# A change to a kernel

A Trainium2 kernel in Tile for eight cores. Each change is traced through the code before it is run; then its result is given, and at the end why.

## The inputs

From the reference program:

~~~python
kernel_name = 'mk_decoder_postln_d1_seqx_r8_0b9aef'
~~~

The reference program's inputs, by name, type and shape, before any split over the cores:

~~~text
x: bfloat16 [16, 256, 128]
ctx_1024: bfloat16 [16, 1601, 128]
L0_attn_Wr: bfloat16 [128, 128]
L0_attn_Wk: bfloat16 [128, 128]
L0_attn_Wv: bfloat16 [128, 128]
L0_attn_Wo: bfloat16 [128, 128]
L0_attn_decay: bfloat16 [128]
L0_attn_ln_w: bfloat16 [128]
L0_xattn_Wq: bfloat16 [128, 1024]
L0_xattn_bq: bfloat16 [1024]
L0_xattn_Wk: bfloat16 [128, 1024]
L0_xattn_bk: bfloat16 [1024]
L0_xattn_Wv: bfloat16 [128, 1024]
L0_xattn_bv: bfloat16 [1024]
L0_xattn_Wo: bfloat16 [1024, 128]
L0_xattn_bo: bfloat16 [128]
L0_ffn_Wr: bfloat16 [128, 8]
L0_ffn_W1: bfloat16 [8, 128, 512]
L0_ffn_W2: bfloat16 [8, 512, 128]
~~~

## The kernel

This version passes the check below. Parts that the changes do not touch are left out, as marked.

~~~python
import ml_dtypes
import numpy as np
from concourse import mybir
import concourse.bass as bass
AF = mybir.ActivationFunctionType
OP = mybir.AluOpType
AX = mybir.AxisListType
BF = mybir.dt.bfloat16
F32 = mybir.dt.float32
U32 = mybir.dt.uint32
I32 = mybir.dt.int32
PSUM = bass.MemoryType.PSUM
P = 128
NU = 4
NCH = 13
H = 16
E = 8
# ... lines 18 to 23 left out
def kernel(tc, ins, outs):
# ... lines 25 to 27 left out
    bf_np = np.concatenate([ident_np, np.triu(np.ones((P, P), np.float32), 1)], axis=1).astype(ml_dtypes.bfloat16)
    consts_np = np.concatenate([ident_np, np.tile(np.arange(E, dtype=np.float32)[None], (P, 1))], axis=1)
    lower_np = np.repeat((np.arange(8)[None, :] < np.arange(8)[:, None]).astype(np.float32), E, axis=1)
# ... lines 31 to 34 left out
    with ExitStack() as es:
        sb = es.enter_context(tc.tile_pool(name="sb", bufs=1))
        wk = es.enter_context(tc.tile_pool(name="wk", bufs=2))
        ep = es.enter_context(tc.tile_pool(name="ep", bufs=8))
        hp = es.enter_context(tc.tile_pool(name="hp", bufs=4))
        psS = es.enter_context(tc.tile_pool(name="psS", bufs=2, space=PSUM))
        psO = es.enter_context(tc.tile_pool(name="psO", bufs=1, space=PSUM))
        psM = es.enter_context(tc.tile_pool(name="psM", bufs=3, space=PSUM))
        pid = nc.sync.partition_id()
        cvec = sb.tile([P, 2], BF, name="cvec")
        nc.sync.dma_start(out=cvec[:, 0:1], in_=ins["L0_attn_decay"][:].rearrange("(p o) -> p o", o=1))
        wa = sb.tile([P, 4, P], BF, name="wa")
        bfc = sb.tile([P, 2 * P], BF, name="bfc")
        nc.scalar.dma_start(out=wa[:, 0, :], in_=ins["L0_attn_Wk"][:, :])
        nc.scalar.dma_start(out=wa[:, 1, :], in_=ins["L0_attn_Wv"][:, :])
        nc.scalar.dma_start(out=wa[:, 2, :], in_=ins["L0_attn_Wr"][:, :])
        nc.scalar.dma_start(out=bfc[:], in_=bf_d[:, :])
        pid = nc.sync.partition_id()
        xs = sb.tile([P, NU, P], BF, name="xs")
# ... lines 54 to 60 stand in the diff
            t = sb.tile([P, NCH, P], BF, name=f"cn{b}")
            nc.gpsimd.memset(t[64:128, 12, :], 0.0)
            cn.append(t)
        def load_ctx(b):
            nc.sync.dma_start(
                out=cn[b][:, 0:12, :],
                in_=ins["ctx_1024"][bass.ds(pid + 8 * b, 1), 0:1536, :].rearrange("o (p j) d -> p (o j) d", j=12),
            )
            nc.sync.dma_start(
                out=cn[b][0:65, 12, :],
                in_=ins["ctx_1024"][bass.ds(pid + 8 * b, 1), 1536:1601, :].rearrange("o p d -> p (o d)"),
# ... lines 72 to 78 left out
        wr = sb.tile([P, E], BF, name="wr")
        consts = sb.tile([P, P + E], F32, name="consts")
        lower = sb.tile([P, 64], F32, name="lower")
        w1 = sb.tile([P, E, 512], BF, name="w1")
        w2 = sb.tile([P, E, 4, P], BF, name="w2")
        load_x(0)
        nc.sync.dma_start(out=wa[:, 3, :], in_=ins["L0_attn_Wo"][:, :])
        nc.sync.dma_start(out=wq[:], in_=ins["L0_xattn_Wq"][:, :])
        nc.sync.dma_start(out=wkk[:], in_=ins["L0_xattn_Wk"][:, :])
        nc.sync.dma_start(out=cvec[:, 1:2], in_=ins["L0_attn_ln_w"][:].rearrange("(p o) -> p o", o=1))
        load_ctx(0)
        with nc.allow_non_contiguous_dma(reason="bias columns"):
            nc.sync.dma_start(out=bqv[:, 0:8], in_=ins["L0_xattn_bq"][:].rearrange("(c p) -> p c", p=P))
        nc.sync.dma_start(out=wv[:], in_=ins["L0_xattn_Wv"][:, :])
# ... lines 93 to 103 left out
        identb = bfc[:, 0:P]
        ub = bfc[:, P:2 * P]
# ... lines 106 to 110 left out
        onesb = sb.tile([P, P], BF, name="onesb")
# ... lines 112 to 121 left out
        mhalf = sb.tile([P, 4], F32, name="mhalf")
        nc.gpsimd.memset(mhalf[:], -0.5)
        zf = sb.tile([P, 256], F32, name="zf")
        nc.gpsimd.memset(zf[:], 0.0)
        xT = sb.tile([P, NU * P], BF, name="xT")
        def x_turn(b):
            pt = psM.tile([P, 1024], BF, tag="m", name="pt")
            for k in range(2):
                nc.tensor.transpose(pt[:, k * P:(k + 1) * P], xs[:, 2 * b + k, :], identb)
            nc.vector.tensor_copy(xT[:, b * 256:b * 256 + 256], pt[:, 0:256])
        asum = sb.tile([P, 4], F32, name="asum")
        s4 = sb.tile([P, 4], F32, name="s4")
        hs = sb.tile([P, 8], F32, name="hs")
        wq3 = sb.tile([P, 4, P], BF, name="wq3")
        waT = sb.tile([P, 4, P], BF, name="waT")
        def tern_scale(i0, i1):
            nc.vector.tensor_reduce(out=asum[:, i0:i1], in_=wa[:, i0:i1, :], axis=AX.X, op=OP.add, apply_absolute_value=True)
            nc.vector.tensor_scalar(s4[:, i0:i1], asum[:, i0:i1], 1.0 / 128, 1e-5, OP.mult, OP.max)
            nc.vector.tensor_scalar(hs[:, i0:i1], s4[:, i0:i1], 0.5, None, OP.mult)
            nc.vector.tensor_scalar(hs[:, 4 + i0:4 + i1], s4[:, i0:i1], -0.5, None, OP.mult)
        def tern(i):
            neg = wk.tile([P, P], BF, tag="neg", name="neg")
            nc.vector.tensor_scalar(neg[:], wa[:, i, :], hs[:, 4 + i:5 + i], None, OP.is_lt)
            nc.vector.scalar_tensor_tensor(wq3[:, i, :], wa[:, i, :], hs[:, i:i + 1], neg[:], OP.is_gt, OP.subtract)
        def tern_turn(i0, i1, pool=psM, tag="m"):
            pt = pool.tile([P, 1024], BF, tag=tag, name="pt")
            for i in range(i0, i1):
                nc.tensor.transpose(pt[:, i * P:(i + 1) * P], wq3[:, i, :], identb)
            return pt
        def tern_put(pt, i0, i1):
            nc.vector.tensor_copy(waT[:, i0:i1, :].rearrange("p a b -> p (a b)"), pt[:, i0 * P:i1 * P])
        dec = sb.tile([P, 1], F32, name="dec")
        decc = sb.tile([P, 1], F32, name="decc")
        dth = sb.tile([P, 1], F32, name="dth")
        gs = sb.tile([P, 256], F32, name="gs")
        nc.vector.memset(gs[:, 0:1], 1e10)
        skv = sb.tile([P, 1], F32, name="skv")
        lnwf = sb.tile([P, 1], F32, name="lnwf")
        sobc = sb.tile([P, P], F32, name="sobc")
        def decay_th():
            nc.scalar.activation(dth[:], cvec[:, 0:1], AF.Tanh, scale=0.5)
# ... lines 163 to 204 stand in the diff
            mv = wk.tile([P, 2], F32, tag="mv", name="mv")
            nc.vector.bn_aggr(mv[:], st6[:])
            rstd = wk.tile([P, 1], F32, tag="rstd", name="rstd")
            ve = wk.tile([P, 1], F32, tag="ve", name="ve")
            nc.vector.tensor_scalar(ve[:], mv[:, 1:2], 1e-5, None, OP.add)
            nc.gpsimd.tensor_tensor(rstd[:], ve[:], mhalf[:, 0:1], OP.pow)
            if mid:
                mid()
            for d in dst:
                nc.vector.tensor_scalar(d, src, mv[:, 0:1], rstd[:], OP.subtract, OP.mult)
        x1 = [sb.tile([P, P], F32, name=f"x1_{u}") for u in range(NU)]
        x1y = [sb.tile([P, P], F32, name=f"x1y_{u}") for u in range(NU)]
        x1T = [sb.tile([P, P], BF, name=f"x1T_{u}") for u in range(NU)]
        x1bs = {}
        def attn_out(u, mid1=None, mid2=None):
            pa = psM.tile([P, 512], F32, tag="m", name="pa")
            nc.tensor.matmul(pa[:, P:P + 1], lhsT=zsq[u][:], rhs=meanb[:], start=True, stop=False)
            nc.tensor.matmul(pa[:, 0:P], lhsT=zhi[u][:], rhs=waT[:, 3, :], start=False, stop=True)
            ms = wk.tile([P, 1], F32, tag="ms", name="ms")
            nc.vector.tensor_scalar(ms[:], pa[:, P:P + 1], 1e-6, None, OP.add)
            rr = wk.tile([P, 1], F32, tag="rr", name="rr")
            nc.gpsimd.tensor_tensor(rr[:], ms[:], mhalf[:, 0:1], OP.pow)
            if mid1:
                mid1()
            t1 = wk.tile([P, P], F32, tag="t1", name="t1")
            nc.vector.scalar_tensor_tensor(t1[:], pa[:, 0:P], rr[:], sobc[:], OP.mult, OP.mult)
            t2 = wk.tile([P, P], F32, tag="t2", name="t2")
            nc.vector.tensor_tensor(t2[:], t1[:], xs[:, u, :], OP.add)
            x1b = wk.tile([P, P], BF, tag="x1b", name="x1b")
            layernorm([x1b[:], x1[u][:]], t2[:], "a", mid2)
            x1bs[u] = x1b
        def attn_turn(u):
            p2 = psM.tile([P, 1024], BF, tag="m", name="p2")
            nc.tensor.transpose(p2[:, 0:P], x1bs[u][:], identb)
            nc.vector.tensor_copy(x1T[u][:], p2[:, 0:P])
        wqT = sb.tile([P, 8, P], BF, name="wqT")
        def wq_turn():
            pt = psS.tile([P, 2048], BF, tag="sc", name="pt")
# ... lines 243 to 245 left out
        def wk_turn():
            pt = psS.tile([P, 2048], BF, tag="sc", name="pt")
# ... lines 248 to 255 left out
            pa4 = psS.tile([P, 1024], F32, tag="sc", name="pa4")
# ... lines 257 to 262 left out
        def make_A_half(c):
            pa2 = psM.tile([P, 512], F32, tag="m", name="pa2")
# ... lines 265 to 271 left out
        def make_qbias():
            pb = psM.tile([P, 512], F32, tag="m", name="pb")
# ... lines 274 to 276 left out
        cT = [sb.tile([P, NCH * P], BF, name=f"cT{b}") for b in range(2)]
        V = [[sb.tile([P, H, 65], BF, name=f"V{b}_{j}") for j in range(NCH)] for b in range(2)]
        for b in range(2):
            for j in range(NCH):
# ... lines 281 to 285 left out
        def ctx_T(b, part, eng):
            j0, j1 = ((0, 7), (7, 13))[part]
            p3 = psM.tile([P, 1024], BF, tag="m", name="p3")
            for j in range(j0, j1):
                nc.tensor.transpose(p3[:, (j - j0) * P:(j - j0 + 1) * P], cn[b][:, j, :], identb)
            if eng == "act":
                nc.scalar.copy(cT[b][:, j0 * P:j1 * P], p3[:, 0:(j1 - j0) * P])
            else:
                nc.vector.tensor_copy(cT[b][:, j0 * P:j1 * P], p3[:, 0:(j1 - j0) * P])
        def ctx_T_all(b):
            p3 = psS.tile([P, 2048], BF, tag="sc", name="p3")
            for j in range(NCH):
                nc.tensor.transpose(p3[:, j * P:(j + 1) * P], cn[b][:, j, :], identb)
            return p3
        def v_half(b, j, hh, eng, pool=None, tag="m"):
            pv2 = (pool or psM).tile([P, 512], F32, tag=tag, name="pv2")
            nc.tensor.matmul(pv2[:], lhsT=cT[b][:, j * P:(j + 1) * P], rhs=wv[:, hh * 512:(hh + 1) * 512], start=True, stop=True)
            src = pv2[:].rearrange("p (h d) -> p h d", d=64)
            dst = V[b][j][:, hh * 8:(hh + 1) * 8, 0:64]
            if eng == "act":
                nc.scalar.copy(dst, src)
            else:
                nc.vector.tensor_copy(dst, src)
        ybias = sb.tile([P, P], F32, name="ybias")
        yrow = sb.tile([1, P], F32, name="yrow")
        def make_yrow():
            pby = psM.tile([P, 512], F32, tag="m", name="pby")
            for c in range(8):
                nc.tensor.matmul(pby[0:1, 0:P], lhsT=bqv[:, 8 + c:9 + c], rhs=wo[:, c, :], start=(c == 0), stop=False)
            nc.tensor.matmul(pby[0:1, 0:P], lhsT=onesb[0:1, 0:1], rhs=bo[:], start=False, stop=True)
            nc.vector.tensor_copy(yrow[:], pby[0:1, 0:P])
        def make_ybias():
            pby = psM.tile([P, 512], F32, tag="m", name="pby")
            nc.tensor.matmul(pby[:, 0:P], lhsT=onesf[0:1, :], rhs=yrow[:], start=True, stop=True)
            nc.vector.tensor_copy(ybias[:], pby[:, 0:P])
        def x1_bias(u):
            nc.gpsimd.tensor_tensor(x1y[u][:], x1[u][:], ybias[:], OP.add)
        den = sb.tile([P, NU, H], F32, name="den")
        x2 = [sb.tile([P, P], F32, name=f"x2_{u}") for u in range(NU)]
# ... lines 325 to 331 stand in the diff
        def finish_group(u, g, po):
            osb = wk.tile([P, 260], F32, tag="osb", name="osb")
            nc.vector.tensor_copy(osb[:], po[:, 0:260])
            o4 = osb[:].rearrange("p (h d) -> p h d", d=65)
            rd = wk.tile([P, 4], F32, tag="rd", name="rd")
            nc.vector.reciprocal(rd[:], o4[:, :, 64])
            ob = wk.tile([P, 4, 64], BF, tag="ob", name="ob")
            nc.vector.tensor_tensor(ob[:], o4[:, :, 0:64], rd[:].unsqueeze(2).to_broadcast([P, 4, 64]), OP.mult)
            nc.gpsimd.tensor_copy(den[:, u, 4 * g:4 * g + 4], o4[:, :, 64])
            obs[u, g] = ob
        def turn_group(u, g):
            ob = obs.pop((u, g))
            p4 = psM.tile([P, 1024], BF, tag="m", name="p4")
            for k in range(2):
                nc.tensor.transpose(p4[:, k * P:(k + 1) * P], ob[:, 2 * k:2 * k + 2, :].rearrange("p a b -> p (a b)"), identb)
            nc.vector.tensor_copy(OTs[u][:, 2 * g:2 * g + 2, :].rearrange("p a b -> p (a b)"), p4[:, 0:2 * P])
        qTs, OTs, xTbs = {}, {}, {}
        def qgroup(u, g):
            if g == 0:
                qTs[u] = wk.tile([P, H, P], BF, tag="qT", name="qT")
            pq = psM.tile([P, 512], F32, tag="m", name="pq")
            for k in range(4):
                nc.tensor.matmul(pq[:, k * P:(k + 1) * P], lhsT=aw[:, 4 * g + k, :], rhs=x1T[u][:], start=(k == 0), stop=(k == 3))
            nc.vector.tensor_tensor(
                qTs[u][:, 4 * g:4 * g + 4, :], pq[:].rearrange("p (a b) -> p a b", a=4),
                qbias[:, 4 * g:4 * g + 4].unsqueeze(2).to_broadcast([P, 4, P]), OP.add,
            )
        pos = {}
        def scores(u, i, between):
            b = u // 2
            S = psS.tile([P, 1024], F32, tag="sc", name="S")
            bus = (2 * i, 2 * i + 1)
            for k, bu in enumerate(bus):
                g, j = divmod(bu, NCH)
# ... lines 366 to 371 left out
            Et = ep.tile([P, 1024], BF, tag="E", name="Et")
            nc.scalar.activation(Et[:], S[:], AF.Exp, scale=0.125)
            return [(u, Et, k, bu) for k, bu in enumerate(bus)]
        def av(item):
            u, Et, k, bu = item
# ... lines 377 to 390 left out
        def post(u):
            py = psM.tile([P, 512], F32, tag="m", name="py")
            for c in range(8):
                nc.tensor.matmul(py[:, 0:P], lhsT=OTs[u][:, c, :], rhs=wo[:, c, :], start=(c == 0), stop=(c == 7))
            t2 = wk.tile([P, P], F32, tag="t2", name="t2")
            nc.vector.tensor_tensor(t2[:], py[:, 0:P], x1y[u][:], OP.add)
            layernorm([x2[u][:]], t2[:], "x")
        xTfs = {}
        def x2_turn(u):
            p5 = psM.tile([P, 512], F32, tag="m", name="p5")
            nc.tensor.transpose(p5[:, 0:P], x2[u][:], identf)
            xTf = wk.tile([P, P], F32, tag="xTf", name="xTf")
            nc.vector.tensor_copy(xTf[:], p5[:, 0:P])
            xTb = wk.tile([P, P], BF, tag="xTb", name="xTb")
            nc.vector.tensor_copy(xTb[:], xTf[:])
            xTbs[u], xTfs[u] = xTb, xTf
        rts = {}
        def route(u):
            xTf = xTfs[u]
            p6 = psM.tile([P, 512], F32, tag="m", name="p6")
            nc.tensor.matmul(p6[:, 0:E], lhsT=xTf[:], rhs=wrf[:], start=True, stop=True)
            lg = wk.tile([P, E], F32, tag="lg", name="lg")
            nc.vector.tensor_copy(lg[:], p6[:, 0:E])
            m8 = wk.tile([P, E], F32, tag="m8", name="m8")
            nc.vector.max(m8[:], lg[:])
            i8 = wk.tile([P, E], U32, tag="i8", name="i8")
            nc.vector.max_index(i8[:], m8[:], lg[:])
            fi = wk.tile([P, 1], F32, tag="fi", name="fi")
            nc.vector.tensor_copy(fi[:], i8[:, 0:1])
            nc.vector.tensor_scalar(oh[u][:], iota8, fi[:], None, OP.is_equal)
            nc.vector.tensor_copy(ohb[u][:], oh[u][:])
            nm = wk.tile([P, 1], F32, tag="nm", name="nm")
            nc.vector.tensor_scalar(nm[:], m8[:, 0:1], -1.0, None, OP.mult)
            rts[u] = (lg, nm)
        def route_p(u):
            lg, nm = rts[u]
            ex = wk.tile([P, E], F32, tag="ex", name="ex")
# ... lines 428 to 440 stand in the diff
                nc.tensor.matmul(pz[:, 0:P], lhsT=hb[:, c * P:(c + 1) * P], rhs=w2[:, e, c, :], start=(c == 0), stop=(c == 3))
            if e == 0:
                nc.vector.tensor_scalar(acc[u][:], pz[:, 0:P], oh[u][:, 0:1], None, OP.mult)
            else:
                nc.vector.scalar_tensor_tensor(acc[u][:], pz[:, 0:P], oh[u][:, e:e + 1], acc[u][:], OP.mult, OP.add)
        def ffn_mm1(u, e, dst):
            w1e = w1[:, e, :].rearrange("p (f c) -> p c f", c=4)
            for c in range(4):
                nc.tensor.matmul(dst[:, c * P:(c + 1) * P], lhsT=w1e[:, c, :], rhs=xTbs[u][:], start=(c == 0), stop=(c == 3))
        hbs_ = {}
        def ffn1(u, e, eng="dve"):
            ph = psM.tile([P, 512], F32, tag="m", name="ph")
            ffn_mm1(u, e, ph[:])
            hb = wk.tile([P, 512], BF, tag="hb", name="hb")
            if eng == "act":
                nc.scalar.activation(hb[:], ph[:], AF.Relu)
            else:
                nc.vector.tensor_scalar(hb[:], ph[:], 0.0, None, OP.max)
# ... lines 459 to 464 stand in the diff
                ph = psS.tile([P, 1024], F32, tag="sc", name="ph")
                for k in range(2):
                    ffn_mm1(u, 2 * e2 + k, ph[:, k * 512:(k + 1) * 512])
                for k in range(2):
                    hb = hp.tile([P, 512], BF, tag="hbt", name="hbt")
                    if k == 0:
                        nc.scalar.activation(hb[:], ph[:, 0:512], AF.Relu)
                    else:
                        nc.vector.tensor_scalar(hb[:], ph[:, 512:1024], 0.0, None, OP.max)
                    hbs.append(hb)
                if e2 > first:
                    for k in range(2):
                        e = 2 * e2 - 2 + k
# ... lines 478 to 486 stand in the diff
            nc.tensor.matmul(p8[:, E:E + 1], lhsT=onesb[:], rhs=bads[b][:], start=True, stop=False)
            for k in range(2):
                nc.tensor.matmul(p8[:, 0:E], lhsT=onesb[:], rhs=ohb[2 * b + k][:], start=False, stop=(k == 1))
            nc.vector.tensor_copy(cnt[:], p8[:, 0:E + 1])
            return cnt
        bads = [sb.tile([P, 1], BF, name=f"bads{b}") for b in range(2)]
        def check_range(b):
            d2 = den[:, 2 * b:2 * b + 2, :].rearrange("p a b -> p (a b)")
            okh = wk.tile([P, 2 * H], F32, tag="okh", name="okh")
            nc.vector.tensor_scalar(okh[:], d2, DEN_MAX, None, OP.is_le)
            okb = wk.tile([P, 2 * H], F32, tag="okb", name="okb")
            oks = wk.tile([P, 1], F32, tag="oks", name="oks")
            nc.vector.scalar_tensor_tensor(okb[:], d2, DEN_MIN, okh[:], OP.is_ge, OP.mult, accum_out=oks[:])
            nc.vector.tensor_scalar(bads[b][:], oks[:], -1.0, 2.0 * H, OP.mult, OP.add)
        def send_counts(b, cnt):
            with tc.collective(replica_groups=GROUPS, shared_outs=[allc[b][:]], sems=1) as cc:
                (rs,) = cc.sems
                cc.remote_dma_broadcast_einops(allc[b][:], cnt[:], remote_sem=rs, repeat="R p f -> S p R f")
# ... lines 505 to 533 stand in the diff
                cc.remote_dma_broadcast_einops(every[b][:], mine[b][:].rearrange("p u d -> p (u d)"), remote_sem=rs2, repeat="R p f -> S p R f")
# ... lines 535 to 549 stand in the diff
            tern_scale(0, 3)
            x_turn(0)
            for i in range(3):
                tern(i)
            spin(2)
            wq_turn()
            pt = tern_turn(0, 3)
            nc.vector.scalar_tensor_tensor(skv[:], s4[:, 0:1], 0.5, s4[:, 1:2], OP.mult, OP.mult)
            decay0()
# ... lines 559 to 603 stand in the diff
        at(24, lambda: ctx_T(1, 1, "dve"))
        for i, (j, hh) in enumerate(halves):
            at(26 + i * 34 // (2 * NCH), lambda i=i, j=j, hh=hh: v_half(1, j, hh, "act" if i % 3 == 0 else "dve"))
        at(25, make_yrow)
        at(27, make_ybias)
# ... lines 609 to 616 stand in the diff
        at(41, lambda: attn_turn(3))
        for u in range(2, 4):
            at(44, lambda u=u: x1_bias(u))
# ... lines 620 to 642 stand in the diff
            if todo:
                todo.pop(0)()
        def av_one(step):
            u, Et, k, bu = pend[0]
            av(pend.pop(0))
            g, j = divmod(bu, NCH)
            if j == NCH - 1:
                at(step + 3, lambda: turn_group(u, g))
                if g == 3 and u < 3:
                    after_unit(u, step)
            return j == NCH - 1
        with tc.manual_schedule(engines={ENG.PE, ENG.Activation}):
            for step in range(26 * NU):
                todo += fills.pop(step, [])
                pend += scores(step // 26, step % 26, fill_one)
                n = max(0, len(pend) - 4)
                if n == 0:
                    fill_one()
                for _ in range(min(n, 4)):
                    last = av_one(step)
                    fill_one()
                    if last:
                        break
                while len(todo) > 1:
                    fill_one()
            step = 26 * NU
            while pend:
                av_one(step)
# ... lines 671 to 695 stand in the diff
            nc.vector.tensor_reduce(out=flg[:, b:b + 1], in_=allc[b][:, :, E], axis=AX.X, op=OP.add)
        flgi = sb.tile([P, 1], I32, name="flgi")
        nc.vector.tensor_tensor(flgi[:], flg[:, 0:1], flg[:, 1:2], OP.add)
        def attention_max(u):
            b = u // 2
            for g in range(4):
                qgroup(u, g)
            Ob = sb.tile([P, H, 64], BF, tag="Obm", name="Ob")
            with tc.For_i(0, H, 1) as h:
                qh = wk.tile([P, P], BF, tag="qh", name="qh")
                nc.vector.tensor_copy(qh[:], qTs[u][:, bass.ds(h, 1), :].rearrange("p a b -> p (a b)"))
                m2 = wk.tile([P, 2], F32, tag="m2m", name="m2")
                Ss = []
                for k in range(2):
                    S = psS.tile([P, 1024], F32, tag="sc", name="S")
# ... lines 711 to 714 left out
                    nc.vector.tensor_reduce(out=m2[:, k:k + 1], in_=S[:, 0:w], axis=AX.X, op=OP.max)
                    Ss.append((S, w))
                nm = wk.tile([P, 1], F32, tag="nmm", name="nm")
                nc.vector.tensor_tensor(nm[:], m2[:, 0:1], m2[:, 1:2], OP.max)
                nc.vector.tensor_scalar(nm[:], nm[:], -0.125, None, OP.mult)
                Em = cn[0][:].rearrange("p a b -> p (a b)")
                nc.vector.memset(Em[:, LK:NCH * P], 0.0)
                for k, (S, w) in enumerate(Ss):
                    nc.scalar.activation(Em[:, k * 1024:k * 1024 + w], S[:, 0:w], AF.Exp, bias=nm[:], scale=0.125)
                ET = cn[1][:].rearrange("p a b -> p (a b)")
                for j0, j1 in ((0, 7), (7, 13)):
                    p3 = psM.tile([P, 1024], BF, tag="m", name="p3")
                    for j in range(j0, j1):
                        nc.tensor.transpose(p3[:, (j - j0) * P:(j - j0 + 1) * P], Em[:, j * P:(j + 1) * P], identb)
                    nc.vector.tensor_copy(ET[:, j0 * P:j1 * P], p3[:, 0:(j1 - j0) * P])
                po = psO.tile([P, 512], F32, tag="o", name="po")
                for j in range(NCH):
                    vh = wk.tile([P, 65], BF, tag="vhm", name="vh")
                    nc.vector.tensor_copy(vh[:], V[b][j][:, bass.ds(h, 1), :].rearrange("p a b -> p (a b)"))
                    nc.tensor.matmul(po[:, 0:65], lhsT=ET[:, j * P:(j + 1) * P], rhs=vh[:], start=(j == 0), stop=(j == NCH - 1))
                rd = wk.tile([P, 1], F32, tag="rdm", name="rd")
                nc.vector.reciprocal(rd[:], po[:, 64:65])
                nc.vector.tensor_scalar(Ob[:, bass.ds(h, 1), :].rearrange("p a b -> p (a b)"), po[:, 0:64], rd[:], None, OP.mult)
            OTs[u] = wk.tile([P, 8, P], BF, tag="OT", name="OT")
            p4 = psM.tile([P, 1024], BF, tag="m", name="p4")
            for k in range(8):
                nc.tensor.transpose(p4[:, k * P:(k + 1) * P], Ob[:, 2 * k:2 * k + 2, :].rearrange("p a b -> p (a b)"), identb)
            nc.vector.tensor_copy(OTs[u][:].rearrange("p a b -> p (a b)"), p4[:])
        outside = nc.values_load(flgi[0:1, 0:1], min_val=0, max_val=1 << 20)
        with tc.If(outside > 0):
            for u in range(NU):
                attention_max(u)
                post(u)
# ... lines 748 to 759 stand in the diff
~~~

## The check

Each version is built for the chip and then run in the instruction-level simulator with its race detector on. The run must end, and the outputs must be finite and agree with the reference within bounds. A version can fail by a data race, a semaphore race, a deadlock, NaN or inf, wrong values, a read of memory that it has not written, or a refusal by the build. The simulator fills memory that was never written with NaN and refuses most reads of bytes that still belong to an earlier tile. Tile gives a tile its slot at its first write; tiles of one tag take their slots in the order in which the code first writes them, while other ready work may be reordered; a deadlock over slots is found when the kernel is built. The race detector takes semaphore waits and drains, with what follows from them, as order. Queue order serves between TensorE's matmuls and transposes, except in the row-tile case below; on another engine it does not order a compute instruction's write after an earlier compute instruction's read, whatever the distance. It also counts as data races, when nothing orders them, two engines on one PSUM bank and 32-partition quadrant, reads included; two matmuls from different row tiles of one tiling mode into one bank and quadrant; and two Pool instructions in which different Q7 cores both read or both write the same 16 partitions, the cores being counted from each operand's start partition. A wait on an engine's compute instruction covers its earlier compute instructions. Most reads of SBUF or PSUM bytes last written under another tensor's name are refused, padding included.

## Change 1, to the kernel above

~~~diff
--- before.py
+++ after.py
@@ -54,7 +54,7 @@
         def load_x(b):
             nc.sync.dma_start(
                 out=xs[:, 2 * b:2 * b + 2, :],
-                in_=ins["x"][bass.ds(pid + 8 * b, 1), :, :].rearrange("o (u p) d -> p (o u) d", p=P),
+                in_=ins["x"][bass.ds(pid + 8 * b, 1), :, :].rearrange("o (p u) d -> p (o u) d", p=P),
             )
         cn = []
         for b in range(2):
@@ -163,42 +163,44 @@
         def decay0():
             nc.vector.tensor_scalar(dec[:], dth[:], 0.5, 0.5, OP.mult, OP.add)
             nc.vector.tensor_scalar(decc[:], dec[:], 1e-7, None, OP.max)
-            nc.vector.tensor_tensor_scan(gs[:, 1:P], decc[:].to_broadcast([P, P - 1]), zf[:, 1:P], 1e10, OP.mult, OP.add)
-        def decay1():
-            nc.vector.tensor_tensor_scan(gs[:, P:256], decc[:].to_broadcast([P, P]), zf[:, 0:P], gs[:, P - 1:P], OP.mult, OP.add)
+            nc.vector.tensor_tensor_scan(gs[:, 1:256], decc[:].to_broadcast([P, 255]), zf[:, 1:256], 1e10, OP.mult, OP.add)
         zhi = [sb.tile([P, P], BF, name=f"zhi{u}") for u in range(NU)]
         zsq = [sb.tile([P, P], BF, name=f"zsq{u}") for u in range(NU)]
-        sts = {}
-        def rwkv_mm(u):
-            s = slice(u * P, (u + 1) * P)
+        rws = {}
+        def in_time(t, b):
+            return t[:, b * 256:(b + 1) * 256].rearrange("q (k p) -> q p k", k=2)
+        def unit_of(t, k):
+            return t[:].rearrange("q (p k) -> q k p", k=2)[:, k, :]
+        def rwkv_mm(b):
+            pr = psM.tile([P, 512], F32, tag="m", name="pr")
+            nc.tensor.matmul(pr[:, 0:256], lhsT=waT[:, 2, :], rhs=in_time(xT, b), start=True, stop=True)
+            rth = wk.tile([P, 256], F32, tag="rth", name="rth")
+            nc.scalar.activation(rth[:], pr[:, 0:256], AF.Tanh, scale=hs[:, 2:3])
             pkv = psM.tile([P, 512], F32, tag="m", name="pkv")
-            for i in range(3):
-                nc.tensor.matmul(pkv[:, i * P:(i + 1) * P], lhsT=waT[:, i, :], rhs=xT[:, s], start=(i == 0), stop=(i == 2))
-            return pkv
-        def rwkv_ew(u, pkv, mid=None):
-            gsl = gs[:, (u % 2) * P:(u % 2 + 1) * P]
-            rth = wk.tile([P, P], F32, tag="rth", name="rth")
-            nc.scalar.activation(rth[:], pkv[:, 2 * P:3 * P], AF.Tanh, scale=hs[:, 2:3])
-            rl = wk.tile([P, P], F32, tag="rl", name="rl")
+            nc.tensor.matmul(pkv[:, 0:256], lhsT=waT[:, 0, :], rhs=in_time(xT, b), start=True, stop=False)
+            nc.tensor.matmul(pkv[:, 256:512], lhsT=waT[:, 1, :], rhs=in_time(xT, b), start=False, stop=True)
+            rl = wk.tile([P, 256], F32, tag="rl", name="rl")
             nc.scalar.activation(rl[:], rth[:], AF.Identity, scale=lnwf[:], bias=lnwf[:])
-            kg = wk.tile([P, P], F32, tag="kg", name="kg")
-            nc.vector.scalar_tensor_tensor(kg[:], gsl, 1.0, pkv[:, 0:P], OP.min, OP.mult)
+            rws[b] = (pkv, rth, rl)
+        def rwkv_state(b, mid=None):
+            pkv, rth, rl = rws[b]
+            kg = wk.tile([P, 256], F32, tag="kg", name="kg")
+            nc.vector.scalar_tensor_tensor(kg[:], gs[:], 1.0, pkv[:, 0:256], OP.min, OP.mult)
             if mid:
                 mid[0]()
-            kv = wk.tile([P, P], F32, tag="kv", name="kv")
-            nc.vector.scalar_tensor_tensor(kv[:], pkv[:, P:2 * P], skv[:], kg[:], OP.mult, OP.mult)
+            kv = wk.tile([P, 256], F32, tag="kv", name="kv")
+            nc.vector.scalar_tensor_tensor(kv[:], pkv[:, 256:512], skv[:], kg[:], OP.mult, OP.mult)
             if mid:
                 mid[1]()
-            st = wk.tile([P, P], F32, tag="st", name="st")
-            ini = 0.0 if u % 2 == 0 else sts[u - 1][:, P - 1:P]
-            nc.vector.tensor_tensor_scan(st[:], decc[:].to_broadcast([P, P]), kv[:], ini, OP.mult, OP.add)
-            sts[u] = st
+            st = wk.tile([P, 256], F32, tag="st", name="st")
+            nc.vector.tensor_tensor_scan(st[:], decc[:].to_broadcast([P, 256]), kv[:], 0.0, OP.mult, OP.add)
+            rws[b] = (st, rth, rl)
+        def rwkv_z(b, k):
+            st, rth, rl = rws[b]
             zz = wk.tile([P, P], BF, tag="zz", name="zz")
-            nc.vector.scalar_tensor_tensor(zz[:], rth[:], 1.0, st[:], OP.add, OP.mult)
-            nc.vector.tensor_tensor(zsq[u][:], zz[:], zz[:], OP.mult)
-            nc.vector.tensor_tensor(zhi[u][:], rl[:], st[:], OP.mult)
-        def rwkv(u):
-            rwkv_ew(u, rwkv_mm(u))
+            nc.vector.scalar_tensor_tensor(zz[:], unit_of(rth, k), 1.0, unit_of(st, k), OP.add, OP.mult)
+            nc.vector.tensor_tensor(zhi[2 * b + k][:], unit_of(rl, k), unit_of(st, k), OP.mult)
+            nc.vector.tensor_tensor(zsq[2 * b + k][:], zz[:], zz[:], OP.mult)
         def layernorm(dst, src, tag, mid=None):
             st6 = wk.tile([P, 6], F32, tag="st6", name="st6")
             nc.vector.bn_stats(st6[:], src)
@@ -325,7 +327,10 @@
         oh = [sb.tile([P, E], F32, name=f"oh_{u}") for u in range(NU)]
         ohb = [sb.tile([P, E], BF, name=f"ohb_{u}") for u in range(NU)]
         ptok = [sb.tile([P, 1], F32, name=f"ptok_{u}") for u in range(NU)]
-        rnk = [sb.tile([P, E], F32, name=f"rnk_{u}") for u in range(NU)]
+        room = [sb.tile([P, 1], F32, name=f"room_{u}") for u in range(NU)]
+        lowoh = [sb.tile([P, 8, E], F32, name=f"lowoh_{u}") for u in range(NU)]
+        low3 = lower[:].rearrange("p (r e) -> p r e", e=E)
+        tot0 = sb.tile([P, E], F32, name="tot0")
         acc = [sb.tile([P, P], F32, name=f"acc_{u}") for u in range(NU)]
         wrf = sb.tile([P, E], F32, name="wrf")
         obs = {}
@@ -428,13 +433,25 @@
             se = wk.tile([P, 1], F32, tag="se", name="se")
             nc.scalar.activation(ex[:], lg[:], AF.Exp, bias=nm[:], accum_out=se[:])
             nc.vector.reciprocal(ptok[u][:], se[:])
-        def rank(u):
+        def rank(b):
             p7 = psM.tile([P, 512], F32, tag="m", name="p7")
-            first = u % 2 == 0
-            nc.tensor.matmul(p7[:, 0:E], lhsT=ub, rhs=ohb[u][:], start=True, stop=first)
-            if not first:
-                nc.tensor.matmul(p7[:, 0:E], lhsT=onesb[:], rhs=ohb[u - 1][:], start=False, stop=True)
-            nc.vector.tensor_copy(rnk[u][:], p7[:, 0:E])
+            for k in range(2):
+                o = p7[:, k * E:(k + 1) * E]
+                nc.tensor.matmul(o, lhsT=ub, rhs=ohb[2 * b][:], start=(k == 0), stop=False)
+                nc.tensor.matmul(o, lhsT=ub, rhs=ohb[2 * b + 1][:], start=False, stop=False)
+            nc.tensor.matmul(p7[:, E:2 * E], lhsT=identb, rhs=ohb[2 * b][:], start=False, stop=True)
+            for k in range(2):
+                u = 2 * b + k
+                rk = wk.tile([P, E], F32, tag="rk", name="rk")
+                if b == 0:
+                    nc.vector.tensor_copy(rk[:], p7[:, k * E:(k + 1) * E])
+                else:
+                    nc.vector.tensor_tensor(rk[:], p7[:, k * E:(k + 1) * E], tot0[:], OP.add)
+                rj = wk.tile([P, E], F32, tag="rj", name="rj")
+                rt = wk.tile([P, 1], F32, tag="rt", name="rt")
+                nc.vector.scalar_tensor_tensor(rj[:], rk[:], 1.0, oh[u][:], OP.mult, OP.mult, accum_out=rt[:])
+                nc.vector.tensor_scalar(room[u][:], rt[:], -1.0, 512.0, OP.mult, OP.add)
+                nc.vector.tensor_tensor(lowoh[u][:], low3, oh[u][:].unsqueeze(1).to_broadcast([P, 8, E]), OP.mult)
         def ffn_mm2(u, e, hb, pool, tag):
             pz = pool.tile([P, 512], F32, tag=tag, name="pz")
             for c in range(4):
@@ -459,6 +476,16 @@
             hbs_[u, e] = hb
         def ffn2(u, e):
             ffn_mm2(u, e, hbs_.pop((u, e)), psM, "m")
+        def ffn_pair1(u, e2):
+            ph = psS.tile([P, 1024], F32, tag="sc", name="ph")
+            hbs = []
+            for k in range(2):
+                ffn_mm1(u, 2 * e2 + k, ph[:, k * 512:(k + 1) * 512])
+            for k in range(2):
+                hb = hp.tile([P, 512], BF, tag="hbt", name="hbt")
+                nc.scalar.activation(hb[:], ph[:, k * 512:(k + 1) * 512], AF.Relu)
+                hbs.append(hb)
+            return hbs
         def ffn_tail(u, first=0):
             hbs = [None] * (2 * first)
             for e2 in range(first, 4):
@@ -478,9 +505,7 @@
                         ffn_mm2(u, e, hbs[e], psM, "m")
             for e in (6, 7):
                 ffn_mm2(u, e, hbs[e], psM, "m")
-        low3 = lower[:].rearrange("p (r e) -> p r e", e=E)
         allc = [sb.tile([P, 8, E + 1], F32, name=f"allc{b}") for b in range(2)]
-        tot0 = sb.tile([P, E], F32, name="tot0")
         def counts(b):
             cnt = wk.tile([P, E + 1], F32, tag="cnt", name="cnt")
             p8 = psM.tile([P, 512], F32, tag="m", name="p8")
@@ -505,29 +530,33 @@
                 cc.wait_inc(rs, 16, acquire=[allc[b][:]])
         mine = [sb.tile([P, 2, P], BF, name=f"mine{b}") for b in range(2)]
         every = [sb.tile([P, 8, 256], BF, name=f"every{b}") for b in range(2)]
-        pre = [sb.tile([P, E], F32, name=f"pre{b}") for b in range(2)]
-        def prefix(b):
-            ml = wk.tile([P, 8, E], F32, tag="ml", name="ml")
-            nc.vector.tensor_tensor(ml[:], allc[b][:, :, 0:E], low3, OP.mult)
-            nc.vector.tensor_reduce(out=pre[b][:], in_=ml[:].rearrange("p r e -> p e r"), axis=AX.X, op=OP.add)
-            if b == 0:
-                nc.vector.tensor_reduce(out=tot0[:], in_=allc[0][:, :, 0:E].rearrange("p r e -> p e r"), axis=AX.X, op=OP.add)
-            else:
-                nc.vector.tensor_tensor(pre[1][:], pre[1][:], tot0[:], OP.add)
+        def totals():
+            nc.vector.tensor_reduce(out=tot0[:], in_=allc[0][:, :, 0:E].rearrange("p r e -> p e r"), axis=AX.X, op=OP.add)
         kps = {}
         def keep(u):
-            rk = wk.tile([P, E], F32, tag="rk", name="rk")
-            nc.vector.tensor_tensor(rk[:], rnk[u][:], pre[u // 2][:], OP.add)
-            rt = wk.tile([P, 1], F32, tag="rt", name="rt")
-            rj = wk.tile([P, E], F32, tag="rj", name="rj")
-            nc.vector.scalar_tensor_tensor(rj[:], rk[:], 1.0, oh[u][:], OP.mult, OP.mult, accum_out=rt[:])
+            ml = wk.tile([P, 8, E], F32, tag="ml", name="ml")
+            rt = wk.tile([P, 1], F32, tag="rtk", name="rt")
+            nc.vector.scalar_tensor_tensor(ml[:], allc[u // 2][:, :, 0:E], 1.0, lowoh[u][:], OP.mult, OP.mult, accum_out=rt[:])
             kps[u] = wk.tile([P, 1], F32, tag=f"kp{u}", name=f"kp{u}")
-            nc.vector.tensor_scalar(kps[u][:], rt[:], 512.0, ptok[u][:], OP.is_lt, OP.mult)
-        def final(u):
-            b, k = divmod(u, 2)
-            t2 = wk.tile([P, P], F32, tag="t2", name="t2")
-            nc.vector.scalar_tensor_tensor(t2[:], acc[u][:], kps[u][:], x2[u][:], OP.mult, OP.add)
-            layernorm([mine[b][:, k, :]], t2[:], "f")
+            nc.vector.tensor_scalar(kps[u][:], rt[:], room[u][:], ptok[u][:], OP.is_lt, OP.mult)
+        def final(b):
+            t2s = []
+            ve = wk.tile([P, 2], F32, tag="ve2", name="ve")
+            mvs = wk.tile([P, 2, 2], F32, tag="mvs", name="mvs")
+            for k in range(2):
+                u = 2 * b + k
+                t2 = wk.tile([P, P], F32, tag=f"t2f{k}", name="t2")
+                nc.vector.scalar_tensor_tensor(t2[:], acc[u][:], kps[u][:], x2[u][:], OP.mult, OP.add)
+                t2s.append(t2)
+            for k in range(2):
+                st6 = wk.tile([P, 6], F32, tag=f"st6f{k}", name="st6")
+                nc.vector.bn_stats(st6[:], t2s[k][:])
+                nc.vector.bn_aggr(mvs[:, k, :], st6[:])
+            nc.vector.tensor_scalar(ve[:], mvs[:, :, 1], 1e-5, None, OP.add)
+            rstd = wk.tile([P, 2], F32, tag="rstd2", name="rstd")
+            nc.gpsimd.tensor_tensor(rstd[:], ve[:], mhalf[:, 0:2], OP.pow)
+            for k in range(2):
+                nc.vector.tensor_scalar(mine[b][:, k, :], t2s[k][:], mvs[:, k, 0:1], rstd[:, k:k + 1], OP.subtract, OP.mult)
         def gather(b):
             with tc.collective(replica_groups=GROUPS, shared_outs=[every[b][:]], sems=1) as cc:
                 (rs2,) = cc.sems
@@ -535,15 +564,15 @@
                 cc.wait_inc(rs2, 16, acquire=[every[b][:]])
             for r4 in range(2):
                 nc.sync.dma_start(
-                    out=out[8 * b + 4 * r4:8 * b + 4 * r4 + 4, :, :].rearrange("r (t p) d -> p (r t) d", p=P),
-                    in_=every[b][:, 4 * r4:4 * r4 + 4, :].rearrange("p r (t d) -> p (r t) d", t=2),
+                    out=out[8 * b + 4 * r4:8 * b + 4 * r4 + 4, :, :].rearrange("r (p t) d -> p r (t d)", p=P),
+                    in_=every[b][:, 4 * r4:4 * r4 + 4, :],
                 )
         ENG = mybir.EngineType
         def spin(n, w=512):
             pw = psO.tile([P, 512], F32, tag="o", name="pw")
             for _ in range(n):
                 nc.tensor.matmul(pw[:, 0:w], lhsT=spn[:, 0:P], rhs=spn[:, 0:w], start=True, stop=True)
-        V_PRE = 4
+        V_PRE = 1
         with tc.manual_schedule(engines={ENG.PE, ENG.Activation, ENG.DVE}):
             spin(8)
             decay_th()
@@ -559,45 +588,44 @@
             tern_put(pt, 0, 3)
             ptk = wk_turn()
             nc.vector.tensor_copy(lnwf[:], cvec[:, 1:2])
-            pkv = rwkv_mm(0)
+            rwkv_mm(0)
             wk_put(ptk, 0)
-            rwkv_ew(0, pkv, [lambda: tern_scale(3, 4), lambda: tern(3)])
+            rwkv_state(0, [lambda: tern_scale(3, 4), lambda: tern(3)])
             dg = sb.tile([P, P], F32, name="dg")
             nc.gpsimd.tensor_scalar(dg[:], identb, s4[:, 3:4], None, OP.mult)
-            spin(3)
+            spin(2)
             p3 = ctx_T_all(0)
             wk_put(ptk, 1)
-            pt = tern_turn(3, 4, psO, "o")
-            tern_put(pt, 3, 4)
+            rwkv_z(0, 0)
             pso = psO.tile([P, 512], F32, tag="o", name="pso")
             nc.tensor.matmul(pso[:, 0:P], lhsT=onesf[:], rhs=dg[:], start=True, stop=True)
+            pt = tern_turn(3, 4)
+            tern_put(pt, 3, 4)
             nc.vector.tensor_copy(sobc[:], pso[:, 0:P])
+            spin(2)
             attn_out(0)
             make_A(0)
             nc.scalar.copy(cT[0][:, 0:7 * P], p3[:, 0:7 * P])
             make_qbias()
-            for k in range(2):
-                v_half(0, k, 0, "act")
+            spin(2)
+            v_half(0, 0, 0, "act")
             nc.scalar.copy(cT[0][:, 7 * P:NCH * P], p3[:, 7 * P:NCH * P])
-            for k in range(2, 4):
-                v_half(0, k, 0, "act")
             attn_turn(0)
             qgroup(0, 0)
-            decay1()
+            rwkv_z(0, 1)
             nc.vector.tensor_copy(wrf[:], wr[:])
         fills = {}
         def at(step, fn):
             fills.setdefault(step, []).append(fn)
         halves = [(j, hh) for hh in range(2) for j in range(NCH)]
         for i, (j, hh) in enumerate(halves[V_PRE:]):
-            at(i, lambda j=j, hh=hh: v_half(0, j, hh, "dve"))
+            at(i * 22 // 25, lambda i=i, j=j, hh=hh: v_half(0, j, hh, "act" if i % 3 == 0 else "dve"))
         at(3, lambda: make_A_half(4))
         at(6, lambda: make_A_half(6))
         for g in range(1, 4):
             at(5 * g - 2, lambda g=g: qgroup(0, g))
-        at(4, lambda: rwkv(1))
-        at(9, lambda: attn_out(1))
-        at(14, lambda: attn_turn(1))
+        at(7, lambda: attn_out(1))
+        at(12, lambda: attn_turn(1))
         for g in range(4):
             at((20, 23, 29, 36)[g], lambda g=g: qgroup(1, g))
         at(22, lambda: ctx_T(1, 0, "dve"))
@@ -609,8 +637,9 @@
         for u in range(2):
             at(28, lambda u=u: x1_bias(u))
         at(24, lambda: x_turn(1))
-        at(27, lambda: rwkv(2))
-        at(30, lambda: rwkv(3))
+        at(27, lambda: rwkv_mm(1))
+        at(28, lambda: rwkv_state(1))
+        at(29, lambda: (rwkv_z(1, 0), rwkv_z(1, 1)))
         at(33, lambda: attn_out(2))
         at(38, lambda: attn_turn(2))
         at(36, lambda: attn_out(3))
@@ -620,23 +649,23 @@
         for u in (2, 3):
             for g in range(4):
                 at(26 * u - 8 + 6 * g, lambda u=u, g=g: qgroup(u, g))
+        cn0 = {}
         def after_unit(u, t):
             at(t + 6, lambda: post(u))
             at(t + 9, lambda: x2_turn(u))
             at(t + 11, lambda: route(u))
             at(t + 15, lambda: route_p(u))
-            at(t + 14, lambda: rank(u))
             for e in range(E if u < 2 else 4):
                 at(t + 12 + 2 * e, lambda e=e: ffn1(u, e, "act" if e % 4 == 3 else "dve"))
                 at(t + 14 + 2 * e, lambda e=e: ffn2(u, e))
             if u == 1:
+                at(t + 15, lambda: rank(0))
                 at(t + 16, lambda: check_range(0))
                 at(t + 17, lambda: cn0.update(c=counts(0)))
                 at(t + 17, lambda: send_counts(0, cn0["c"]))
-                at(t + 30, lambda: (prefix(0), keep(0), keep(1)))
-                at(t + 32, lambda: (final(0), final(1)))
-                at(t + 35, lambda: gather(0))
-        cn0 = {}
+                at(t + 30, lambda: (totals(), keep(0), keep(1)))
+                at(t + 32, lambda: final(0))
+                at(t + 33, lambda: gather(0))
         pend = []
         todo = []
         def fill_one():
@@ -671,25 +700,36 @@
                 todo += fills.pop(step, [])
                 fill_one()
                 step += 1
-            while fills or todo:
-                todo += fills.pop(step, [])
-                while todo:
-                    fill_one()
-                step += 1
-        post(3)
-        ffn_tail(2, 2)
-        x2_turn(3)
-        route(3)
-        route_p(3)
-        rank(3)
-        check_range(1)
-        send_counts(1, counts(1))
-        ffn_tail(3)
-        prefix(1)
+            rest = todo + [f for st in sorted(fills) for f in fills[st]]
+            turn_last = rest.pop()
+            for f in rest:
+                f()
+            tail2 = ffn_pair1(2, 2)
+            tail3 = ffn_pair1(2, 3)
+            turn_last()
+            post(3)
+            for e in range(4, 6):
+                ffn_mm2(2, e, tail2[e - 4], psM, "m")
+            for e in range(6, 8):
+                ffn_mm2(2, e, tail3[e - 6], psM, "m")
+            spin(6)
+            x2_turn(3)
+            route(3)
+            check_range(1)
+            h = ffn_pair1(3, 0)
+            route_p(3)
+            h += ffn_pair1(3, 1)
+            cn1 = counts(1)
+            send_counts(1, cn1)
+            rank(1)
+            for e2 in range(4):
+                for k in range(2):
+                    ffn_mm2(3, 2 * e2 + k, h[2 * e2 + k], psM, "m")
+                if e2 < 2:
+                    h += ffn_pair1(3, e2 + 2)
         keep(2)
         keep(3)
-        final(2)
-        final(3)
+        final(1)
         gather(1)
         flg = sb.tile([P, 2], F32, name="flg")
         for b in range(2):
@@ -748,12 +788,13 @@
                 x2_turn(u)
                 route(u)
                 route_p(u)
-                rank(u)
                 ffn_tail(u)
             for b in range(2):
+                rank(b)
                 send_counts(b, counts(b))
-                prefix(b)
+                if b == 0:
+                    totals()
                 for k in range(2):
                     keep(2 * b + k)
-                    final(2 * b + k)
+                final(b)
                 gather(b)
~~~

### Trace

1. Hunks in the diff's order:
   - `load_x`: token index becomes 2p+u.
   - `decay0`: one scan fills `gs[:, 1:256]`; `decay1` is gone.
   - `rwkv_*`: handled per batch, with `pr` and `pkv` in psM tag "m", 256-wide wk tiles, and the views `in_time` and `unit_of`.
   - `room`, `lowoh` replace `rnk`, and `low3`, `tot0` move up; `rank(b)` uses one "m" bank.
   - `ffn_pair1`: psS "sc", hp "hbt".
   - `totals`, `keep` and `final(b)` are rewritten; `out` is stored as `(p t)`.
   - `V_PRE` goes from 4 to 1; the prologue is reordered.
   - The V fills move to `at(i * 22 // 25, ...)`, one in three on ACT and the others on DVE; the RWKV fills, the tail and the fallback are rewritten.

2. Does token order survive? `xs[p, 2b+k]` holds token 2p+k, so `xT` column b*256+k*128+p holds it. `in_time` walks p, then k, so output column 2p+k is time 2p+k. `unit_of` selects columns 2p+k at step 2: k=0 gives 0,2,...,254 and k=1 gives 1,3,...,255. `zhi[2b+k]` therefore has token 2p+k in column p, as `xs[:, u, :]` has in partition p. At the end `"r (p t) d -> p r (t d)"` places `every[p, r, t*128+d]` at token 2p+t. The permutation is undone.

3. Does the longer scan have its operands? `gs[:, 1:256]`, the 255-wide broadcast and `zf[:, 1:256]` agree, and `zf` is 256 wide and memset in full. `gs[:, 0:1]` is memset to 1e10. All 256 columns are written before `kg` reads them.

4. Are the `pkv` flags sound? `pkv[:, 0:256]` has start=True and `pkv[:, 256:512]` start=False, in one 2 KiB bank. The Trainium skill's PSUM page says the first clears the bits of the whole bank, and a later write onto clear columns overwrites. The second half is correct. `pr` has its own slot and is read by Tanh alone.

5. Does `rank` count the right tokens? Columns 0:8 get ub·oh0 + ub·oh1, all tokens with p' < p. Columns 8:16 get the same plus identity·oh0, which adds token 2p ahead of token 2p+1. Only the first matmul has start=True, so columns 8:16 begin with clear bits. For b=1 `tot0` is added; `totals()` stands at t+30 of unit 1, before `rank(1)` in the tail. In the fallback `totals()` also precedes `rank(1)`. The old test, rank + lower < 512, is now lower < 512 - rank, in exact small integers.

6. Does `final` read only written bytes? `bn_aggr` fills `mvs[:, 0, :]` and `mvs[:, 1, :]` before `ve` reads `mvs[:, :, 1]`. `mhalf[:, 0:2]` lies in a memset tile and `rstd` has two columns. GpSimd touches SBUF only. Nothing is missing.

7. Prologue slots: `pr` and `pkv` take two of the three "m" slots, `tern_turn(3, 4)` the third, and `pa` follows once Tanh has read `pr`. In psO, `pso` is read by the `sobc` copy before the next `spin(2)` needs that slot; that copy waits only on earlier PE work. `rwkv_z(0, 0)` precedes `attn_out(0)`, and `rwkv_z(0, 1)` precedes `attn_out(1)` at step 7. No cycle appears.

8. When is each V half written? `halves` runs through all j for hh=0 first, so `halves[1:][i]` is (1+i, 0) for i = 0..11. The step is i*22//25:
   - j=1: 0, j=2: 0, j=3: 1, j=4: 2, j=5: 3, j=6: 4
   - j=7: 132//25 = 5, j=8: 154//25 = 6, j=9: 176//25 = 7
   - j=10: 198//25 = 7, j=11: 220//25 = 8, j=12: 242//25 = 9

   Only j=0 is done in the prologue.

9. When is each V tile read? Each step appends two items, `bus = (2 * i, 2 * i + 1)`, and `n = max(0, len(pend) - 4)`.
   - Step 0: 2 pending, none popped. Step 1: 4 pending, none.
   - Step 2: 6 pending, bu 0 and 1 popped. Step 3: 2, 3. Step 4: 4, 5.
   - Step 5: 6, 7. Step 6: 8, 9. Step 7: 10, 11. Step 8: 12, then the break.

   In unit 0, bu below 13 has g=0 and j=bu, so `av` for j falls in step 2 + j//2.

10. Does any read come before its write? j=7 is written and read in step 5 and j=8 in step 6, so those rest on the fills drained between scores. For j=9 the read is in step 6, while `v_half(0, 9, 0)` joins `todo` only at step 7 through `todo += fills.pop(step, [])`. `fill_one` pops `todo` alone, so nothing can bring it forward. j=10 (read 7, queued 7 but behind j=9), j=11 (read 7, written 8) and j=12 (read 8, written 9) are late as well.

11. Check against the old spacing: with `V_PRE = 4`, j=4+i was written at step i. j=9 came at step 5 against a read at 6, j=11 at 7 against 7, and j=12 at 8 against 8. The method matches a passing kernel that was just in time; the new spacing is behind it.

12. Could other bytes cover the read? Printed writes to `V[0][9][:, 0:8, 0:64]` come from `v_half` alone. The body of `av` and the per-tile initialisation of V are left out. The 65th column must come from that initialisation, and nothing printed shows it filling columns 0:64. PE is under `manual_schedule`, and dependencies follow the traced order, so the later `v_half` becomes a write after the read. The matmul takes V columns nobody has written, which the simulator holds as NaN.

13. The tail, briefly: `ffn_pair1` holds four "hbt" slots for unit 2. For unit 3 `h` gains each new pair after the preceding two `ffn_mm2` calls, so the ring of four fits.

14. Forecast: the token permutation, the rank algebra and the slots hold. The fault met first is the group-0 `av` for j=9, traced ahead of `v_half(0, 9, 0)` and certain on every schedule. It should show as a read of never-written SBUF, with NaN as its consequence if the simulator names it later.

Verdict before the run: it reads memory that it has not written, or goes out of bounds (chance of passing: 6 in 100).

### Result

The version read memory that it had not written, or went out of bounds.

~~~text
concourse.bass_interp.WorkerFailure: Worker process crashed during simulation: 1 (exit code 1), 2 (exit code 1), 3 (exit code 1), 4 (exit code 1), 5 (exit code 1), 6 (exit code 1), 7 (exit code 1), 8 (exit code 1)
Worker 1 raised RuntimeError: Attempt to read data for sbuf tensor V0_9_229 (id: 78) accessed memory that's partially uninitialized
(The other workers' errors are in this exception's `raised`, and on stderr.)
~~~

## Trying a fix

Step 10 found this fault: worker 1's `V0_9_229` is `V[0][9]`, read at step 6 but first filled at step 7 by `i * 22 // 25`. The repair tried is a timetable that also puts j=10, j=11 and j=12 ahead of steps 7 and 8, with `V_PRE = 1` kept.

~~~diff
--- before.py
+++ after.py
@@ -620,5 +620,5 @@
         halves = [(j, hh) for hh in range(2) for j in range(NCH)]
         for i, (j, hh) in enumerate(halves[V_PRE:]):
-            at(i * 22 // 25, lambda i=i, j=j, hh=hh: v_half(0, j, hh, "act" if i % 3 == 0 else "dve"))
+            at(i * 2 // 3, lambda i=i, j=j, hh=hh: v_half(0, j, hh, "act" if i % 3 == 0 else "dve"))
         at(3, lambda: make_A_half(4))
         at(6, lambda: make_A_half(6))
~~~

With `i * 2 // 3`, j=9 is queued at step 5, j=10 and 11 at 6, j=12 at 7, each a step before its read; one leftover entry is still popped in time. The hh=1 halves end at step 16, before their reads from 15 to 21, j=0 at step 8. Slots and rings keep their sizes. The remaining risk is a fault in the RWKV, rank or tail rewrite that the early stop hid. Chance of passing: 79 in 100.

The patched version passed the check.

The run confirms that the new timetable closes the read of j=9 and that the check meets no second fault; the patched version was not run on a chip. The patch cures the fault and keeps `V_PRE = 1`, but gives up part of the spread: batch 0's last half comes at step 16, not 21. "before their reads from 15 to 21" is loosely put: of the hh=1 halves, j=0 is queued at step 8 and read at 15, j=12 is queued at 16 and read at 21. "ahead of steps 7 and 8" asks for more than a repair needs: step 11 shows j=11 and j=12 queued in the very steps of their reads in the kernel that passes. No other place needs mending.

## Why change 1 failed

The deciding rule is Tile's dependency tracking: a read depends on the writes emitted before it in Python order, so a write emitted later cannot feed it. The message shows that the simulator refuses such a read. Four halves written in the prologue and one more per step protected these lines before the change.

A chip would be harmed as well: the matmul would multiply by whatever SBUF held there, giving wrong attention outputs (not run).

The trace in hindsight. The forecast was right. Steps 8 to 10 decided it, and they hold, as does the comparison with the old spacing in step 11. Step 12 rested on two left-out parts, the body of `av` and the initialisation of V. The result settles them for j=9: part of what was read was unwritten. It does not reach j=10, j=11 and j=12, since the run stopped earlier; the patched version moves all four ahead of their reads and passes. Step 14 left the form of the failure open; it was the refused read, with no NaN reported.

To carry over. When a change moves producers from a prologue into stepped fills, compute each producer's step and its first consumer's step, since a read emitted ahead of its write gets no dependency on it.
